# Whole hand-synchronised kernel: SSM scan and projection with layernorm, top-2 expert routing, split-fp16 expert FFN, final layernorm

A Trainium2 kernel in raw Bass, reviewed for correctness before it was run.

## The reference

~~~python
import numpy as np
import jax
import jax.numpy as jnp
def _softmax(x, axis=-1):
    return jax.nn.softmax(x, axis=axis)
def _gelu(x):
    return jax.nn.gelu(x, approximate=True)
def _silu(x):
    return jax.nn.silu(x)
def _sigmoid(x):
    return jax.nn.sigmoid(x)
def _layernorm(x, axis=-1, eps=1e-05):
    m = jnp.mean(x, axis=axis, keepdims=True)
    v = jnp.var(x, axis=axis, keepdims=True)
    return (x - m) / jnp.sqrt(v + eps)
def _scatter_add(tgt, idx, src, axis=0):
    return tgt.at[idx].add(src)
def _segment_sum(src, seg, n):
    return jax.ops.segment_sum(src, seg, n)
kernel_name = 'mk_seq_postln_d1_jaxref_r4_8f288c'
def setup_inputs(seed: int=0):
    np.random.seed(seed)
    _w = jnp.asarray
    def _L0_attn_setup():
        import jax, jax.numpy as jnp
        import numpy as np
        B, T, D = (8, 1024, 256)
        def _ssm_scan(a_bc, bx):
            def combine(e1, e2):
                a1, u1 = e1
                a2, u2 = e2
                return (a1 * a2, a2 * u1 + u2)
            _, y = jax.lax.associative_scan(combine, (a_bc, bx), axis=1)
            return y
        key = jax.random.key(seed)
        k_x, k_a, k_b, k_w, k_bo = jax.random.split(key, 5)
        x = jax.random.normal(k_x, (B, T, D), dtype=jnp.float32)
        a = jax.random.normal(k_a, (D,), dtype=jnp.float32) * 0.5
        b = jax.random.normal(k_b, (D,), dtype=jnp.float32)
        w_out = jax.random.normal(k_w, (D, D), dtype=jnp.float32) * (1.0 / np.sqrt(D))
        b_out = jax.random.normal(k_bo, (D,), dtype=jnp.float32) * 0.01
        return {'x': x, 'a': a, 'b': b, 'w_out': w_out, 'b_out': b_out}
    _L0_attn_in = _L0_attn_setup()
    def _L0_ffn_setup():
        import jax, jax.numpy as jnp
        import numpy as np
        N_EXPERTS = 8
        TOP_K = 2
        key = jax.random.key(seed)
        k1, k2, k3, k4 = jax.random.split(key, 4)
        B, T, C, H, E = (2, 512, 256, 1024, N_EXPERTS)
        x = jax.random.normal(k1, (B, T, C), dtype=jnp.float32)
        router_w = jax.random.normal(k2, (E, C), dtype=jnp.float32) * 0.02
        w1 = jax.random.normal(k3, (E, C, H), dtype=jnp.float32) * (1.0 / np.sqrt(C))
        w2 = jax.random.normal(k4, (E, H, C), dtype=jnp.float32) * (1.0 / np.sqrt(H))
        return {'x': x, 'router_w': router_w, 'w1': w1, 'w2': w2}
    _L0_ffn_in = _L0_ffn_setup()
    _d = {'L0_attn_x': _L0_attn_in['x'], 'L0_attn_a': _L0_attn_in['a'], 'L0_attn_b': _L0_attn_in['b'], 'L0_attn_w_out': _L0_attn_in['w_out'], 'L0_attn_b_out': _L0_attn_in['b_out'], 'L0_ffn_router_w': _L0_ffn_in['router_w'], 'L0_ffn_w1': _L0_ffn_in['w1'], 'L0_ffn_w2': _L0_ffn_in['w2']}
    _x0 = _d['L0_attn_x']
    _d['L0_attn_x'] = jax.random.normal(jax.random.fold_in(jax.random.key(seed), 1), (8, 512, 256), dtype=_x0.dtype)
    del _x0
    return _d
def reference(L0_attn_x, L0_attn_a, L0_attn_b, L0_attn_w_out, L0_attn_b_out, L0_ffn_router_w, L0_ffn_w1, L0_ffn_w2):
    def _L0_attn_ref(x, a, b, w_out, b_out):
        import jax, jax.numpy as jnp
        import numpy as np
        B, T, D = (8, 1024, 256)
        def _ssm_scan(a_bc, bx):
            def combine(e1, e2):
                a1, u1 = e1
                a2, u2 = e2
                return (a1 * a2, a2 * u1 + u2)
            _, y = jax.lax.associative_scan(combine, (a_bc, bx), axis=1)
            return y
        ah = jnp.tanh(a)
        bx = b * x
        a_bc = jnp.broadcast_to(ah, x.shape)
        y = _ssm_scan(a_bc, bx)
        return jnp.einsum('btd,ed->bte', y, w_out) + b_out
    def _L0_ffn_ref(x, router_w, w1, w2):
        import jax, jax.numpy as jnp
        import numpy as np
        N_EXPERTS = 8
        TOP_K = 2
        B, T, C = x.shape
        E = N_EXPERTS
        xf = x.reshape(-1, C)
        logits = jnp.einsum('nc,ec->ne', xf, router_w)
        probs = jax.nn.softmax(logits, axis=-1)
        top_w, top_i = jax.lax.top_k(probs, TOP_K)
        top_w = top_w / jnp.sum(top_w, axis=-1, keepdims=True)
        comb = jnp.einsum('nk,nke->ne', top_w, jax.nn.one_hot(top_i, E, dtype=xf.dtype))
        h = jax.nn.gelu(jnp.einsum('nc,ech->enh', xf, w1), approximate=False)
        y = jnp.einsum('enh,ehc->enc', h, w2)
        out = jnp.einsum('ne,enc->nc', comb, y)
        return out.reshape(B, T, C)
    x = L0_attn_x
    x = _layernorm(x + _L0_attn_ref(x, L0_attn_a, L0_attn_b, L0_attn_w_out, L0_attn_b_out), axis=-1)
    x = _layernorm(x + _L0_ffn_ref(x, L0_ffn_router_w, L0_ffn_w1, L0_ffn_w2), axis=-1)
    return x
_drawn_inputs = setup_inputs
def setup_inputs(seed=0):
    import zlib
    import numpy as np
    out = dict(_drawn_inputs(seed))
    spreads = {}
    factors = {}
    for name, (base, spread) in spreads.items():
        noise = np.random.default_rng([zlib.crc32(name.encode()), seed]).standard_normal(out[name].shape)
        drawn = base * np.exp(spread * noise) if base else spread * noise
        out[name] = jnp.asarray(drawn.astype(out[name].dtype))
    for name, factor in factors.items():
        out[name] = (out[name] * factor).astype(out[name].dtype)
    return out
~~~

## The kernel

A first version; none has passed the check yet.

The kernel runs the layer in three phases written directly for five engines, with the main loop of each phase software-pipelined by `skewed`. Phase one scans, projects, normalises and computes router logits, while the expert weights stream into `wbuf` and are squared to obtain a power-of-two scale. Routing turns the top-2 choices into 128-row expert tiles. Weights, activations and hidden values are each split into two fp16 parts, so that fp16 matmuls keep near-fp32 accuracy, and a last phase combines the two expert outputs and normalises.

~~~python
from contextlib import ExitStack
import concourse.bass as bass
from concourse import mybir
F32 = mybir.dt.float32
F16 = mybir.dt.float16
BF16 = mybir.dt.bfloat16
I32 = mybir.dt.int32
U32 = mybir.dt.uint32
ALU = mybir.AluOpType
ACT = mybir.ActivationFunctionType
AX = mybir.AxisListType
P = 128
EPS = 1e-5
XS = 2048.0
S_TOP = 16384.0
def later(c):
    return not isinstance(c, int) or c >= 2
def skewed(eng, n, stages):
    deepest = max(lag for lag, _ in stages)
    lo = deepest + 2 + (deepest % 2)
    hi = n - (n - lo) % 2
    def straight(steps):
        for s in steps:
            for lag, stage in stages:
                if 0 <= s - lag < n:
                    stage(s - lag, (s - lag) % 2, (s - lag) // 2)
    straight(range(lo))
    with eng.Fori(lo // 2, hi // 2) as i:
        for v in range(2):
            for lag, stage in stages:
                stage(i * 2 + (v - lag), (v - lag) % 2, i + (v - lag) // 2)
    straight(range(hi, n + deepest))
def build(nc, x, a, b, w_out, b_out, router_w, w1, w2, out, xh_rows, xs_rows, y_rows):
    B, S, D = x.shape
    E, _, H = w1.shape
    N = B * S
    NT = N // P
    DC = D // P
    HC = H // P
    K = 2
    CT = 2
    CH = CT * P
    NCH = N // CH
    NJ = (K * N - E) // P + E
    WE = DC * H
    assert S == 2 * CH and WE == HC * D and DC == 2 and NT * E <= 512
    x_c = x.rearrange("b (h k p) d -> (b h) p k d", h=2, p=P)
    out_c = out.rearrange("b (h k p) d -> (b h) p k d", h=2, p=P)
    xh_c = xh_rows.rearrange("(c k p) n -> c p k n", k=CT, p=P)
    xs_c = xs_rows.rearrange("(c k p) n -> c p k n", k=CT, p=P)
    y_c = y_rows.rearrange("(s c k p) n -> s c p k n", s=K, k=CT, p=P)
    w_c = [w1.rearrange("e (c p) h -> e p c h", p=P), w2.rearrange("e (c p) n -> e p c n", p=P)]
    with ExitStack() as ctx:
        def sb(name, shape, dt):
            return ctx.enter_context(nc.sbuf_tensor(name, shape, dt))
        def sem(name):
            return ctx.enter_context(nc.semaphore(name))
        def pair(name):
            return [sem(f"{name}{u}") for u in range(2)]
        bank = [ctx.enter_context(nc.psum_tensor(f"bank{i}", [P, 512], F32)) for i in range(8)]
        wbuf = [sb(f"wbuf{m}", [P, E + 1, WE], F32) for m in range(2)]
        spare = [w[:, 0, :] for w in wbuf]
        wpart = [w[:, :, :].rearrange("p e n -> p (e n)").bitcast(F16) for w in wbuf]
        def w16(m, e, off, n):
            return wpart[m][:, bass.ds(e * (2 * WE) + off, n)]
        ident = sb("ident", [P, P], F32)
        ident16 = sb("ident16", [P, P], F16)
        before16 = sb("before16", [P, P], F16)
        ones16 = sb("ones16", [P, P], F16)
        rev = sb("rev", [P, NT, E], F32)
        iota_r = sb("iota_r", [P, P], F32)
        keep = sb("keep", [P, E, NT], F32)
        tile_k = sb("tile_k", [P, E, NT], F32)
        code = sb("code", [P, NT], F32)
        iota_j = sb("iota_j", [P, NJ, E], F32)
        zero_e = sb("zero_e", [P, E], F32)
        one_e = sb("one_e", [P, E], F32)
        ab = sb("ab", [P, 2, DC], F32)
        th = sb("th", [P, DC], F32)
        decay = spare[1][:, 0:512].rearrange("p (c n) -> p c n", c=DC)
        bout = spare[1][:, 512:1024].rearrange("p (c n) -> p c n", c=CT)
        woT = spare[1][:, 1024:1536].rearrange("p (c n) -> p c n", c=DC)
        wo = spare[0][:, 0:512].rearrange("p (c n) -> p c n", c=DC)
        rw = spare[0][0:E, 512:512 + D]
        ones_ch = spare[0][:, 768:768 + CH]
        rwT = sb("rwT", [P, DC, E], F32)
        def ring(name, shape, dt):
            return [sb(f"{name}{u}", shape, dt) for u in range(2)]
        xin = ring("xin", [P, CT, D], F32)
        xpb = ring("xpb", [P, CT, D], F32)
        ybx = ring("ybx", [P, 2, DC, CH], F32)
        y = [v[:, 0] for v in ybx]
        bx = [v[:, 1] for v in ybx]
        res = ring("res", [P, CT, D], F32)
        xs = ring("xs", [P, CT, D], F32)
        xhl = ring("xhl", [P, CT, 2 * D], F16)
        xsT = ring("xsT", [P, DC * CH], F32)
        stats = ring("stats", [P, CT, 6], F32)
        mv = ring("mv", [P, CT, 2], F32)
        std = ring("std", [P, CT], F32)
        rstd = ring("rstd", [P, CT], F32)
        shift = ring("shift", [P, CT], F32)
        eps1 = sb("eps1", [P, 1], F32)
        eps2 = sb("eps2", [P, 1], F32)
        junk = spare[0][:, 1024:2048].bitcast(BF16)
        sq = sb("sq", [P, 2, E], F32)
        sqm = sb("sqm", [P, 2], F32)
        sqa = sb("sqa", [P, 2], F32)
        top = sb("top", [P, 2], F32)
        pow2 = sb("pow2", [P, 2], F32)
        ipow2 = sb("ipow2", [P, 2], F32)
        ws = sb("ws", [P, 2], F32)
        hs = sb("hs", [P, 1], F32)
        unz = sb("unz", [P, 1], F32)
        uny = sb("uny", [P, 1], F32)
        def rt(name, shape=(P, NT, E), dt=F32):
            return sb(name, list(shape), dt)
        lg, ex, pr = rt("lg"), rt("ex"), rt("pr")
        eq, oh1, oh2 = rt("eq"), rt("oh1"), rt("oh2")
        mx, sm, rs = rt("mx", (P, NT)), rt("sm", (P, NT)), rt("rs", (P, NT))
        p1, p2, k1 = rt("p1", (P, NT)), rt("p2", (P, NT)), rt("k1", (P, NT))
        wab = rt("wab", (P, K, NT))
        both = rt("both", (P, E, NT), F16)
        ptot, incl, slot = rt("ptot", (P, E, NT)), rt("incl", (P, E, NT)), rt("slot", (P, E, NT))
        cnt, nt, endt, base = rt("cnt", (P, E)), rt("nt", (P, E)), rt("endt", (P, E)), rt("base", (P, E))
        sl = rt("sl", (P, K, NT))
        sli, slr_i, slj_i = (rt(n, (P, K, NT), I32) for n in ("sli", "slr_i", "slj_i"))
        slr, slj = rt("slr", (P, K, NT)), rt("slj", (P, K, NT))
        past = rt("past", (1, NJ, E))
        expf = rt("expf", (1, NJ))
        expert = rt("expert", (1, NJ + 1), I32)
        row1h = [rt(f"row1h{i}", (P, P), F16) for i in range(4)]
        col1h = [rt(f"col1h{i}", (P, NJ), F16) for i in range(4)]
        v0, vs, va, vneg, vk = (rt(n, (P, NJ)) for n in ("v0", "vs", "va", "vneg", "vk"))
        tok = rt("tok", (P, NJ))
        src = rt("src", (P, NJ), U32)
        dst = rt("dst", (P, NJ), U32)
        isrc = ring("isrc", [P, 1], U32)
        idst = ring("idst", [P, 1], U32)
        xg = [v[:, 0] for v in xhl]
        xgT = [v[:, 1] for v in xhl]
        g = [v[:, :, :, :].rearrange("p s c n -> p (s c n)") for v in ybx]
        hh = [v[:, :].bitcast(F16) for v in xsT]
        hl = [v[:, :, :].rearrange("p k d -> p (k d)").bitcast(F16) for v in xpb]
        ys = [v[:, 0] for v in res]
        xf, yf0, yf1, rf, of = bx, xpb, xin, res, xs
        yf = [yf0, yf1]
        small_loaded = sem("small_loaded")
        consts_made = sem("consts_made")
        iota_made = sem("iota_made")
        th_ready = sem("th_ready")
        decay_ready = sem("decay_ready")
        param_T = sem("param_T")
        param_ready = sem("param_ready")
        x_loaded = pair("x_loaded")
        xT_done = sem("xT_done")
        bx_done = sem("bx_done")
        scan_done = sem("scan_done")
        proj_done = sem("proj_done")
        xpb_done = sem("xpb_done")
        add_done = sem("add_done")
        stat_done = sem("stat_done")
        mv_done = sem("mv_done")
        std_done = sem("std_done")
        rstd_done = sem("rstd_done")
        norm_done = sem("norm_done")
        hi_done = sem("hi_done")
        lo_done = sem("lo_done")
        xh_stored = pair("xh_stored")
        xs_stored = pair("xs_stored")
        t2_done = sem("t2_done")
        xsT_done = sem("xsT_done")
        logit_done = sem("logit_done")
        w_loaded = pair("w_loaded")
        sq_done = sem("sq_done")
        sqa_done = sem("sqa_done")
        top_done = sem("top_done")
        scales_ready = sem("scales_ready")
        whi_done = sem("whi_done")
        w_ready = sem("w_ready")
        dve_step = sem("dve_step")
        ex_in = sem("ex_in")
        ex_out = sem("ex_out")
        both_ready = sem("both_ready")
        rank_done = sem("rank_done")
        onehot_ready = sem("onehot_ready")
        onehot_used = sem("onehot_used")
        place_done = sem("place_done")
        route_ready = sem("route_ready")
        isrc_ready = sem("isrc_ready")
        idst_ready = sem("idst_ready")
        xg_loaded = pair("xg_loaded")
        xgT_done = sem("xgT_done")
        xgT_ready = sem("xgT_ready")
        up_done = sem("up_done")
        gelu_done = sem("gelu_done")
        hh_done = sem("hh_done")
        h_ready = sem("h_ready")
        down_done = sem("down_done")
        ys_ready = sem("ys_ready")
        y_stored = pair("y_stored")
        f_loaded = pair("f_loaded")
        f_half = sem("f_half")
        f_sum = sem("f_sum")
        f_stat = sem("f_stat")
        f_mv = sem("f_mv")
        f_std = sem("f_std")
        f_rstd = sem("f_rstd")
        f_out = sem("f_out")
        f_stored = pair("f_stored")
        block = ctx.enter_context(nc.Block())
        @block.sync
        def _(sp):
            def load_x(c, u, half):
                if later(c):
                    sp.wait_ge(xT_done, c - 1)
                    sp.wait_ge(xpb_done, c - 1)
                sp.dma_start(xin[u][:, :, :], x_c[bass.ds(c, 1)].rearrange("a p k d -> (a p) k d")
                             ).then_inc(x_loaded[u], 16)
            def store_x(c, u, half):
                sp.wait_ge(norm_done, c + 1)
                sp.dma_start(xs_c[bass.ds(c, 1)].rearrange("a p k n -> (a p) k n"), xs[u][:, :, :]
                             ).then_inc(xs_stored[u], 16)
                sp.wait_ge(hi_done, c + 1)
                sp.wait_ge(lo_done, c + 1)
                sp.dma_start(xh_c[bass.ds(c, 1)].rearrange("a p k n -> (a p) k n"), xhl[u][:, :, :]
                             ).then_inc(xh_stored[u], 16)
            for c in range(2):
                load_x(c, c, 0)
            with nc.allow_non_contiguous_dma(reason="two vectors, one element a partition"):
                sp.dma_start(ab[:, 0, :], a.rearrange("(c p) -> p c", p=P)).then_inc(small_loaded, 16)
                sp.dma_start(ab[:, 1, :], b.rearrange("(c p) -> p c", p=P)).then_inc(small_loaded, 16)
            sp.dma_start(wo[:, :, :], w_out.rearrange("(c p) d -> p c d", p=P)).then_inc(small_loaded, 16)
            sp.dma_start(rw[:, :], router_w).then_inc(small_loaded, 16)
            for k in range(CT):
                sp.dma_start(bout[:, k, :], b_out.partition_broadcast(P)).then_inc(small_loaded, 16)
            skewed(sp, NCH - 2, [(0, lambda c, u, half: load_x(c + 2, u, half + 1)),
                                 (2, store_x)])
            for c in range(NCH - 2, NCH):
                store_x(c, c % 2, c // 2)
            def load_f(c, u, half):
                if later(c):
                    sp.wait_ge(f_sum, CT * (c - 1))
                sp.dma_start(xf[u][:, :, :], xs_c[bass.ds(c, 1)].rearrange("a p k n -> (a p) k n")
                             ).then_inc(f_loaded[u], 16)
                for s in range(K):
                    sp.dma_start(yf[s][u][:, :, :],
                                 y_c[s, bass.ds(c, 1)].rearrange("a p k n -> (a p) k n")
                                 ).then_inc(f_loaded[u], 16)
            def store_f(c, u, half):
                sp.wait_ge(f_out, CT * (c + 1))
                sp.dma_start(out_c[bass.ds(c, 1)].rearrange("a p k d -> (a p) k d"), of[u][:, :, :]
                             ).then_inc(f_stored[u], 16)
            for u in range(2):
                sp.wait_ge(xs_stored[u], 16 * (NCH // 2))
                sp.wait_ge(y_stored[u], 16 * ((NJ + 1 - u) // 2))
            skewed(sp, NCH, [(0, load_f), (2, store_f)])
            for u in range(2):
                sp.wait_ge(f_stored[u], 16 * (NCH // 2))
        @block.gpsimd
        def _(pool):
            made = [0]
            def fill(ins):
                made[0] += 1
                ins.then_inc(iota_made, 1)
                pool.wait_ge(iota_made, made[0])
            nc.gpsimd.memset(ones_ch[:, :], 1.0)
            nc.gpsimd.memset(eps1[:, :], EPS / XS ** 2)
            nc.gpsimd.memset(eps2[:, :], EPS * XS ** 2)
            fill(nc.gpsimd.memset(ident[:, :], 0.0))
            fill(nc.gpsimd.affine_select(out=ident[:, :], in_=ident[:, :], compare_op=ALU.not_equal, fill=1.0,
                                         base=0, pattern=[[-1, P]], channel_multiplier=1))
            nc.gpsimd.tensor_copy(ident16[:, :], ident[:, :]).then_inc(consts_made, 1)
            def residual(c, u, half):
                pool.wait_ge(x_loaded[u], 16 * (half + 1))
                if later(c):
                    pool.wait_ge(add_done, c - 1)
                nc.gpsimd.tensor_tensor(xpb[u][:, :, :], xin[u][:, :, :], bout[:, :, :], ALU.add
                                        ).then_inc(xpb_done, 1)
            def low_part(c, u, half):
                pool.wait_ge(hi_done, c + 1)
                nc.gpsimd.tensor_tensor(xhl[u][:, :, D:2 * D], xs[u][:, :, :], xhl[u][:, :, 0:D], ALU.subtract
                                        ).then_inc(lo_done, 1)
            pool.wait_ge(small_loaded, 16 * 6)
            skewed(pool, NCH, [(0, residual), (3, low_part)])
            fill(nc.gpsimd.memset(ones16[:, :], 1.0))
            nc.gpsimd.affine_select(out=before16[:, :], in_=ones16[:, :], compare_op=ALU.is_gt, fill=0.0,
                                    base=0, pattern=[[1, P]], channel_multiplier=-1)
            nc.gpsimd.iota(rev[:, :, :], pattern=[[0, NT], [-1, E]], base=E, channel_multiplier=0,
                           allow_small_or_imprecise_dtypes=True)
            nc.gpsimd.iota(iota_r[:, :], pattern=[[1, P]], base=0, channel_multiplier=0,
                           allow_small_or_imprecise_dtypes=True)
            nc.gpsimd.iota(tile_k[:, :, :], pattern=[[0, E], [P, NT]], base=0, channel_multiplier=0,
                           allow_small_or_imprecise_dtypes=True)
            nc.gpsimd.iota(iota_j[:, :, :], pattern=[[1, NJ], [0, E]], base=0, channel_multiplier=0,
                           allow_small_or_imprecise_dtypes=True)
            nc.gpsimd.iota(code[:, 0:NT // 2], pattern=[[P, NT // 2]], base=1, channel_multiplier=1,
                           allow_small_or_imprecise_dtypes=True)
            nc.gpsimd.iota(code[:, NT // 2:NT], pattern=[[-P, NT // 2]], base=-1, channel_multiplier=-1,
                           allow_small_or_imprecise_dtypes=True)
            nc.gpsimd.memset(keep[:, :, 1:NT], 1.0)
            nc.gpsimd.memset(keep[:, :, 0:1], 0.0)
            nc.gpsimd.memset(one_e[:, :], 1.0)
            nc.gpsimd.memset(zero_e[:, :], 0.0).then_inc(consts_made, 1)
            pool.wait_ge(sqa_done, 1)
            nc.gpsimd.partition_all_reduce(sqa[:, :], sqm[:, :], P, bass.bass_isa.ReduceOp.max
                                           ).then_inc(sqa_done, 1)
            def gather(j, u, half):
                if later(j):
                    pool.wait_ge(xg_loaded[u], 16 * half)
                nc.gpsimd.tensor_copy(isrc[u][:, :], src[:, bass.ds(j, 1)]).then_inc(isrc_ready, 1)
                pool.wait_ge(isrc_ready, j + 1)
                if later(j):
                    pool.wait_ge(xgT_done, j - 1)
                nc.gpsimd.indirect_dma_start(
                    out=xg[u][:, :], out_offset=None, in_=xh_rows,
                    in_offset=bass.IndirectOffsetOnAxis(ap=isrc[u][:, 0:1], axis=0)).then_inc(xg_loaded[u], 16)
            def scatter(j, u, half):
                if later(j):
                    pool.wait_ge(y_stored[u], 16 * half)
                nc.gpsimd.tensor_copy(idst[u][:, :], dst[:, bass.ds(j, 1)]).then_inc(idst_ready, 1)
                pool.wait_ge(idst_ready, j + 1)
                pool.wait_ge(ys_ready, j + 1)
                nc.gpsimd.indirect_dma_start(
                    out=y_rows, out_offset=bass.IndirectOffsetOnAxis(ap=idst[u][:, 0:1], axis=0),
                    in_=ys[u][:, :], in_offset=None, bounds_check=K * N - 1, oob_is_err=False
                    ).then_inc(y_stored[u], 16)
            for u in range(2):
                pool.wait_ge(xh_stored[u], 16 * (NCH // 2))
            pool.wait_ge(route_ready, 1)
            skewed(pool, NJ, [(0, gather), (3, scatter)])
        @block.tensor
        def _(pe):
            def transpose_x(c, u, half):
                pe.wait_ge(x_loaded[u], 16 * (half + 1))
                if later(c):
                    pe.wait_ge(bx_done, c - 1)
                for dc in range(DC):
                    for k in range(CT):
                        last = pe.transpose(bank[u][:, dc * CH + k * P:dc * CH + (k + 1) * P],
                                            xin[u][:, k, dc * P:(dc + 1) * P], ident[:, :])
                last.then_inc(xT_done, 1)
            def project(c, u, half):
                pe.wait_ge(scan_done, c + 1)
                if later(c):
                    pe.wait_ge(add_done, c - 1)
                for k in range(CT):
                    for dc in range(DC):
                        last = pe.matmul(bank[2 + u][:, k * D:(k + 1) * D], y[u][:, dc, k * P:(k + 1) * P],
                                         woT[:, dc, :], start=(dc == 0), stop=(dc == DC - 1))
                last.then_inc(proj_done, 1)
            def transpose_xs(c, u, half):
                pe.wait_ge(norm_done, c + 1)
                if later(c):
                    pe.wait_ge(xsT_done, c - 1)
                for dc in range(DC):
                    for k in range(CT):
                        last = pe.transpose(bank[4 + u][:, dc * CH + k * P:dc * CH + (k + 1) * P],
                                            xs[u][:, k, dc * P:(dc + 1) * P], ident[:, :])
                last.then_inc(t2_done, 1)
            def logits(c, u, half):
                pe.wait_ge(xsT_done, c + 1)
                for k in range(CT):
                    for dc in range(DC):
                        last = pe.matmul(bank[6][:, bass.ds((c * CT + k) * E, E)],
                                         xsT[u][:, dc * CH + k * P:dc * CH + (k + 1) * P],
                                         rwT[:, dc, :], start=(dc == 0), stop=(dc == DC - 1))
                last.then_inc(logit_done, 1)
            pe.wait_ge(consts_made, 1)
            pe.wait_ge(small_loaded, 16 * 6)
            for dc in range(DC):
                for ec in range(DC):
                    pe.transpose(bank[7][:, dc * D + ec * P:dc * D + (ec + 1) * P],
                                 wo[:, ec, dc * P:(dc + 1) * P], ident[:, :])
                last = pe.transpose(bank[6][:, dc * E:(dc + 1) * E], rw[:, dc * P:(dc + 1) * P],
                                    ident[0:E, 0:E])
            last.then_inc(param_T, 1)
            pe.wait_ge(param_ready, 1)
            skewed(pe, NCH, [(0, transpose_x), (2, project), (4, transpose_xs), (5, logits)])
            pe.wait_ge(both_ready, 1)
            pe.wait_ge(consts_made, 2)
            both_v = both[:, :, :].rearrange("p e t -> p (e t)")
            pe.matmul(bank[5][:, 0:E * NT], before16[:, :], both_v, start=True, stop=True)
            pe.matmul(bank[4][:, 0:E * NT], ones16[:, :], both_v, start=True, stop=True).then_inc(rank_done, 1)
            for t in range(NT):
                for k in range(K):
                    n = t * K + k
                    pe.wait_ge(onehot_ready, n + 1)
                    pe.matmul(bank[k][:, 0:NJ], row1h[n % 4][:, :], col1h[n % 4][:, :],
                              start=(t == 0), stop=(t == NT - 1)).then_inc(onehot_used, 1)
            def transpose_g(j, u, half):
                pe.wait_ge(xg_loaded[u], 16 * (half + 1))
                if later(j):
                    pe.wait_ge(xgT_ready, j - 1)
                t16 = bank[4 + u][:, :].bitcast(F16)
                for q in range(4):
                    last = pe.transpose(t16[:, q * P:(q + 1) * P], xg[u][:, q * P:(q + 1) * P], ident16[:, :])
                last.then_inc(xgT_done, 1)
            def up(j, u, half):
                pe.wait_ge(xgT_ready, j + 1)
                e = pe.value_load(expert[0:1, bass.ds(j, 1)], min_val=0, max_val=E - 1)
                if later(j):
                    pe.wait_ge(gelu_done, 2 * (j - 1))
                hi, lo = xgT[u][:, 0:D], xgT[u][:, D:2 * D]
                for hc in range(HC):
                    o = bank[2 * u + hc // 4][:, (hc % 4) * P:(hc % 4 + 1) * P]
                    for dc in range(DC):
                        c = slice(dc * P, (dc + 1) * P)
                        w_hi = w16(0, e, dc * H + hc * P, P)
                        w_lo = w16(0, e, WE + dc * H + hc * P, P)
                        pe.matmul(o, w_hi, hi[:, c], start=(dc == 0), stop=False)
                        pe.matmul(o, w_hi, lo[:, c], start=False, stop=False)
                        last = pe.matmul(o, w_lo, hi[:, c], start=False, stop=(dc == DC - 1))
                    if hc % 4 == 3:
                        last.then_inc(up_done, 1)
            def down(j, u, half):
                e = pe.value_load(expert[0:1, bass.ds(j, 1)], min_val=0, max_val=E - 1)
                if later(j):
                    pe.wait_ge(ys_ready, j - 1)
                o = bank[6 + u][:, 0:D]
                for hc in range(HC):
                    if hc % 4 == 0:
                        pe.wait_ge(h_ready, 2 * j + hc // 4 + 1)
                    c = slice(hc * P, (hc + 1) * P)
                    w_hi = w16(1, e, hc * D, D)
                    w_lo = w16(1, e, WE + hc * D, D)
                    pe.matmul(o, hh[u][:, c], w_hi, start=(hc == 0), stop=False)
                    pe.matmul(o, hh[u][:, c], w_lo, start=False, stop=False)
                    last = pe.matmul(o, hl[u][:, c], w_hi, start=False, stop=(hc == HC - 1))
                last.then_inc(down_done, 1)
            pe.wait_ge(route_ready, 1)
            pe.wait_ge(w_ready, 2 * E)
            skewed(pe, NJ, [(0, transpose_g), (1, up), (2, down)])
        @block.scalar
        def _(act):
            def load_w(n):
                act.dma_start(wbuf[n % 2][:, bass.ds(n // 2 + 1, 1), :].rearrange("p a n -> p (a n)"),
                              w_c[n % 2][n // 2]).then_inc(w_loaded[n % 2], 16)
            def square_w(c, u, half):
                act.wait_ge(w_loaded[u], 16 * (half + 1))
                act.activation(junk[:, :], wbuf[u][:, bass.ds(half + 1, 1), :].rearrange("p a n -> p (a n)"),
                               ACT.Square, accum_out=sq[:, u, bass.ds(half, 1)]).then_inc(sq_done, 1)
            def load_weights(c, u, half):
                dstv = wbuf[u][:, bass.ds(half + 1, 1), :].rearrange("p a (c n) -> p (a c) n", c=w_c[u].shape[2])
                act.dma_start(dstv, w_c[u][bass.ds(half, 1)].rearrange("a p c n -> (a p) c n")
                              ).then_inc(w_loaded[u], 16)
            def scale_b(c, u, half):
                act.wait_ge(xT_done, c + 1)
                if later(c):
                    act.wait_ge(scan_done, c - 1)
                for dc in range(DC):
                    last = act.activation(bx[u][:, dc, :], bank[u][:, dc * CH:(dc + 1) * CH], ACT.Copy,
                                          scale=ab[:, 1, dc:dc + 1])
                last.then_inc(bx_done, 1)
            def deviation(c, u, half):
                act.wait_ge(mv_done, c + 1)
                if later(c):
                    act.wait_ge(rstd_done, c - 1)
                act.activation(std[u][:, :], mv[u][:, :, 1], ACT.Sqrt, bias=eps1[:, 0:1], scale=XS ** -2
                               ).then_inc(std_done, 1)
            def high_part(c, u, half):
                act.wait_ge(norm_done, c + 1)
                if later(c):
                    act.wait_ge(xh_stored[u], 16 * half)
                    act.wait_ge(lo_done, c - 1)
                act.activation(xhl[u][:, :, 0:D], xs[u][:, :, :], ACT.Copy).then_inc(hi_done, 1)
            def copy_xsT(c, u, half):
                act.wait_ge(t2_done, c + 1)
                if later(c):
                    act.wait_ge(logit_done, c - 1)
                act.activation(xsT[u][:, :], bank[4 + u][:, :], ACT.Copy).then_inc(xsT_done, 1)
            act.wait_ge(small_loaded, 16 * 6)
            act.activation(th[:, :], ab[:, 0, :], ACT.Tanh).then_inc(th_ready, 1)
            act.wait_ge(param_T, 1)
            act.activation(rwT[:, :, :].rearrange("p c e -> p (c e)"), bank[6][:, 0:DC * E], ACT.Copy)
            act.activation(woT[:, :, :].rearrange("p c e -> p (c e)"), bank[7][:, :], ACT.Copy
                           ).then_inc(param_ready, 1)
            act.wait_ge(consts_made, 1)
            skewed(act, NCH, [(0, load_weights), (0, scale_b), (3, deviation), (4, high_part), (4, copy_xsT),
                              (3, square_w)])
            act.wait_ge(sqa_done, 2)
            act.activation(top[:, :], sqa[:, :], ACT.Sqrt).then_inc(top_done, 1)
            act.wait_ge(ex_in, 1)
            act.activation(ex[:, :, :], ex[:, :, :], ACT.Exp, scale=1.0 / XS).then_inc(ex_out, 1)
            act.wait_ge(scales_ready, 1)
            for e in range(E):
                for m in range(2):
                    n = 2 * e + m
                    if e:
                        act.wait_ge(w_ready, n - 1)
                    act.activation(w16(m, e, 0, WE), wbuf[m][:, e + 1, :], ACT.Copy, scale=ws[:, m:m + 1]
                                   ).then_inc(whi_done, 1)
            def gelu(j, u, half):
                for q in range(2):
                    act.wait_ge(up_done, 2 * j + q + 1)
                    if later(j):
                        act.wait_ge(h_ready, 2 * (j - 1))
                    act.activation(g[u][:, q * 512:(q + 1) * 512], bank[2 * u + q][:, :], ACT.Gelu,
                                   scale=unz[:, 0:1]).then_inc(gelu_done, 1)
            def copy_y(j, u, half):
                act.wait_ge(down_done, j + 1)
                if later(j):
                    act.wait_ge(y_stored[u], 16 * half)
                act.activation(ys[u][:, :], bank[6 + u][:, 0:D], ACT.Copy).then_inc(ys_ready, 1)
            skewed(act, NJ, [(0, gelu), (1, copy_y)])
            def f_deviation(c, u, half):
                act.wait_ge(f_mv, c + 1)
                if later(c):
                    act.wait_ge(f_rstd, 2 * (c - 1))
                act.activation(std[u][:, :], mv[u][:, :, 1], ACT.Sqrt, bias=eps2[:, 0:1]).then_inc(f_std, 1)
            def f_apply(c, u, half):
                act.wait_ge(f_rstd, 2 * (c + 1))
                if later(c):
                    act.wait_ge(f_stored[u], 16 * half)
                for k in range(CT):
                    act.activation(of[u][:, k, :], rf[u][:, k, :], ACT.Identity, bias=shift[u][:, k:k + 1],
                                   scale=rstd[u][:, k:k + 1]).then_inc(f_out, 1)
            skewed(act, NCH, [(0, f_deviation), (1, f_apply)])
        @block.vector
        def _(dve):
            def scan(c, u, half):
                dve.wait_ge(bx_done, c + 1)
                if later(c):
                    dve.wait_ge(proj_done, c - 1)
                if u == 1:
                    dve.wait_ge(scan_done, c)
                for dc in range(DC):
                    last = dve.tensor_tensor_scan(
                        out=y[u][:, dc, :], data0=decay[:, dc, :], data1=bx[u][:, dc, :],
                        initial=0.0 if u == 0 else y[0][:, dc, CH - 1:CH], op0=ALU.mult, op1=ALU.add)
                last.then_inc(scan_done, 1)
            def add(c, u, half):
                dve.wait_ge(proj_done, c + 1)
                dve.wait_ge(xpb_done, c + 1)
                dve.tensor_tensor(res[u][:, :, :].rearrange("p k d -> p (k d)"), bank[2 + u][:, :],
                                  xpb[u][:, :, :].rearrange("p k d -> p (k d)"), ALU.add).then_inc(add_done, 1)
            def statistics(c, u, half):
                dve.wait_ge(add_done, c + 1)
                for k in range(CT):
                    last = dve.bn_stats(stats[u][:, k, :], res[u][:, k, :])
                last.then_inc(stat_done, 1)
                dve.wait_ge(stat_done, c + 1)
                for k in range(CT):
                    last = dve.bn_aggr(mv[u][:, k, :], stats[u][:, k, :])
                last.then_inc(mv_done, 1)
            def normalise(c, u, half):
                dve.wait_ge(std_done, c + 1)
                dve.reciprocal(rstd[u][:, :], std[u][:, :]).then_inc(rstd_done, 1)
                if later(c):
                    dve.wait_ge(xs_stored[u], 16 * half)
                    dve.wait_ge(t2_done, c - 1)
                    dve.wait_ge(hi_done, c - 1)
                    dve.wait_ge(lo_done, c - 1)
                dve.wait_ge(rstd_done, c + 1)
                for k in range(CT):
                    last = dve.tensor_scalar(xs[u][:, k, :], res[u][:, k, :], mv[u][:, k, 0:1],
                                             rstd[u][:, k:k + 1], ALU.subtract, ALU.mult)
                last.then_inc(norm_done, 1)
            dve.wait_ge(th_ready, 1)
            dve.wait_ge(consts_made, 1)
            for dc in range(DC):
                last = dve.tensor_scalar(decay[:, dc, :], ones_ch[:, :], th[:, dc:dc + 1], None, ALU.mult)
            last.then_inc(decay_ready, 1)
            dve.wait_ge(decay_ready, 1)
            skewed(dve, NCH, [(1, scan), (2, add), (3, normalise), (2, statistics)])
            step = [0]
            def link(ins):
                step[0] += 1
                ins.then_inc(dve_step, 1)
                dve.wait_ge(dve_step, step[0])
            def over_e(v):
                return v[:, :].unsqueeze(2).to_broadcast([P, NT, E])
            def over_t(v):
                return v[:, :].unsqueeze(2).to_broadcast([P, E, NT])
            def te(v):
                return v[:, :, :].rearrange("p e t -> p t e")
            dve.wait_ge(sq_done, 2 * E)
            dve.tensor_reduce(sqm[:, :], sq[:, :, :], AX.X, ALU.max).then_inc(sqa_done, 1)
            dve.wait_ge(logit_done, NCH)
            dve.wait_ge(consts_made, 2)
            link(dve.tensor_copy(lg[:, :, :].rearrange("p t e -> p (t e)"), bank[6][:, 0:NT * E]))
            link(dve.tensor_reduce(mx[:, :], lg[:, :, :], AX.X, ALU.max))
            dve.tensor_tensor(ex[:, :, :], lg[:, :, :], over_e(mx), ALU.subtract).then_inc(ex_in, 1)
            dve.wait_ge(top_done, 1)
            link(dve.tensor_scalar(top[:, :], top[:, :], 2.0 ** -40, None, ALU.max))
            link(dve.tensor_scalar(pow2[:, :].bitcast(I32), top[:, :].bitcast(I32), 0x7F800000, None,
                                   ALU.bitwise_and))
            link(dve.reciprocal(ipow2[:, :], pow2[:, :]))
            link(dve.tensor_scalar(ws[:, :], ipow2[:, :], S_TOP, None, ALU.mult))
            dve.tensor_scalar(unz[:, :], pow2[:, 0:1], 1.0 / (S_TOP * XS), None, ALU.mult)
            link(dve.tensor_scalar(hs[:, :], ipow2[:, 0:1], S_TOP / 256, None, ALU.mult))
            dve.scalar_tensor_tensor(out=uny[:, :], in0=pow2[:, 0:1], scalar=256 * XS / S_TOP ** 2,
                                     in1=pow2[:, 1:2], op0=ALU.mult, op1=ALU.mult).then_inc(scales_ready, 1)
            dve.wait_ge(ex_out, 1)
            link(dve.tensor_reduce(sm[:, :], ex[:, :, :], AX.X, ALU.add))
            link(dve.reciprocal(rs[:, :], sm[:, :]))
            link(dve.tensor_tensor(pr[:, :, :], ex[:, :, :], over_e(rs), ALU.mult))
            link(dve.tensor_reduce(p1[:, :], pr[:, :, :], AX.X, ALU.max))
            link(dve.tensor_tensor(eq[:, :, :], pr[:, :, :], over_e(p1), ALU.is_equal))
            link(dve.tensor_tensor(eq[:, :, :], eq[:, :, :], rev[:, :, :], ALU.mult))
            link(dve.tensor_reduce(k1[:, :], eq[:, :, :], AX.X, ALU.max))
            link(dve.tensor_tensor(oh1[:, :, :], rev[:, :, :], over_e(k1), ALU.is_equal))
            link(dve.scalar_tensor_tensor(out=pr[:, :, :], in0=oh1[:, :, :], scalar=-4.0, in1=pr[:, :, :],
                                          op0=ALU.mult, op1=ALU.add))
            link(dve.tensor_reduce(p2[:, :], pr[:, :, :], AX.X, ALU.max))
            link(dve.tensor_tensor(eq[:, :, :], pr[:, :, :], over_e(p2), ALU.is_equal))
            link(dve.tensor_tensor(eq[:, :, :], eq[:, :, :], rev[:, :, :], ALU.mult))
            link(dve.tensor_reduce(k1[:, :], eq[:, :, :], AX.X, ALU.max))
            link(dve.tensor_tensor(oh2[:, :, :], rev[:, :, :], over_e(k1), ALU.is_equal))
            dve.tensor_tensor(te(both), oh1[:, :, :], oh2[:, :, :], ALU.add).then_inc(both_ready, 1)
            link(dve.tensor_tensor(sm[:, :], p1[:, :], p2[:, :], ALU.add))
            link(dve.reciprocal(rs[:, :], sm[:, :]))
            link(dve.tensor_scalar(rs[:, :], rs[:, :], uny[:, 0:1], None, ALU.mult))
            dve.tensor_tensor(wab[:, 0, :], p1[:, :], rs[:, :], ALU.mult)
            dve.tensor_tensor(wab[:, 1, :], p2[:, :], rs[:, :], ALU.mult)
            dve.wait_ge(rank_done, 1)
            link(dve.tensor_copy(ptot[:, :, :].rearrange("p e t -> p (e t)"), bank[4][:, 0:E * NT]))
            link(dve.tensor_tensor_scan(out=incl[:, :, :].rearrange("p e t -> p (e t)"),
                                        data0=keep[:, :, :].rearrange("p e t -> p (e t)"),
                                        data1=ptot[:, :, :].rearrange("p e t -> p (e t)"),
                                        initial=0.0, op0=ALU.mult, op1=ALU.add))
            link(dve.tensor_copy(cnt[:, :], incl[:, :, NT - 1]))
            link(dve.tensor_tensor(slot[:, :, :], tile_k[:, :, :], over_t(cnt), ALU.is_lt))
            link(dve.tensor_reduce(nt[:, :], slot[:, :, :], AX.X, ALU.add))
            link(dve.tensor_tensor_scan(out=endt[:, :], data0=one_e[:, :], data1=nt[:, :], initial=0.0,
                                        op0=ALU.mult, op1=ALU.add))
            link(dve.tensor_tensor(base[:, :], endt[:, :], nt[:, :], ALU.subtract))
            link(dve.tensor_scalar(base[:, :], base[:, :], float(P), None, ALU.mult))
            link(dve.tensor_tensor(incl[:, :, :], incl[:, :, :], ptot[:, :, :], ALU.subtract))
            link(dve.tensor_tensor(incl[:, :, :], incl[:, :, :], over_t(base), ALU.add))
            link(dve.tensor_tensor(slot[:, :, :].rearrange("p e t -> p (e t)"), bank[5][:, 0:E * NT],
                                   incl[:, :, :].rearrange("p e t -> p (e t)"), ALU.add))
            dve.tensor_tensor(eq[:, :, :], oh1[:, :, :], te(slot), ALU.mult)
            link(dve.tensor_tensor(ex[:, :, :], oh2[:, :, :], te(slot), ALU.mult))
            dve.tensor_reduce(sl[:, 0, :], eq[:, :, :], AX.X, ALU.add)
            link(dve.tensor_reduce(sl[:, 1, :], ex[:, :, :], AX.X, ALU.add))
            link(dve.tensor_copy(sli[:, :, :], sl[:, :, :]))
            dve.tensor_scalar(slr_i[:, :, :], sli[:, :, :], P - 1, None, ALU.bitwise_and)
            link(dve.tensor_scalar(slj_i[:, :, :], sli[:, :, :], 7, None, ALU.logical_shift_right))
            dve.tensor_copy(slr[:, :, :], slr_i[:, :, :])
            link(dve.tensor_copy(slj[:, :, :], slj_i[:, :, :]))
            for t in range(NT):
                for k in range(K):
                    n = t * K + k
                    if n >= 4:
                        dve.wait_ge(onehot_used, n - 3)
                    dve.tensor_scalar(row1h[n % 4][:, :], iota_r[:, :], slr[:, k, t:t + 1], None, ALU.is_equal)
                    dve.tensor_scalar(col1h[n % 4][:, :], iota_r[:, 0:NJ], slj[:, k, t:t + 1],
                                      code[:, t:t + 1], ALU.is_equal, ALU.mult).then_inc(onehot_ready, 1)
            link(dve.tensor_tensor(past[:, :, :], iota_j[0:1, :, :],
                                   endt[0:1, :].unsqueeze(1).to_broadcast([1, NJ, E]), ALU.is_ge))
            link(dve.tensor_reduce(expf[:, :], past[:, :, :], AX.X, ALU.add))
            dve.tensor_scalar(expert[:, 0:NJ], expf[:, :], float(E - 1), None, ALU.min)
            dve.wait_ge(onehot_used, NT * K)
            link(dve.tensor_copy(v0[:, :], bank[0][:, 0:NJ]))
            dve.tensor_tensor(vs[:, :], bank[1][:, 0:NJ], v0[:, :], ALU.add)
            link(dve.tensor_scalar(vk[:, :], bank[1][:, 0:NJ], 0.0, float(N), ALU.not_equal, ALU.mult))
            link(dve.tensor_scalar(vneg[:, :], vs[:, :], 0.0, float(N // 2), ALU.is_lt, ALU.mult))
            dve.tensor_scalar(v0[:, :], vs[:, :], 0.0, 4.0 * N, ALU.is_equal, ALU.mult)
            link(dve.scalar_tensor_tensor(out=va[:, :], in0=vs[:, :], scalar=-1.0, in1=vs[:, :],
                                          op0=ALU.mult, op1=ALU.max))
            link(dve.tensor_tensor(va[:, :], va[:, :], vneg[:, :], ALU.add))
            link(dve.tensor_scalar(tok[:, :], va[:, :], -1.0, 0.0, ALU.add, ALU.max))
            dve.tensor_copy(src[:, :], tok[:, :])
            link(dve.tensor_tensor(tok[:, :], tok[:, :], vk[:, :], ALU.add))
            link(dve.tensor_tensor(tok[:, :], tok[:, :], v0[:, :], ALU.add))
            dve.tensor_copy(dst[:, :], tok[:, :]).then_inc(route_ready, 1)
            for e in range(E):
                for m in range(2):
                    dve.wait_ge(whi_done, 2 * e + m + 1)
                    dve.scalar_tensor_tensor(out=w16(m, e, WE, WE), in0=wbuf[m][:, e + 1, :],
                                             scalar=ws[:, m:m + 1], in1=w16(m, e, 0, WE),
                                             op0=ALU.mult, op1=ALU.subtract).then_inc(w_ready, 1)
            def columns(j, u, half):
                dve.wait_ge(xgT_done, j + 1)
                if later(j):
                    dve.wait_ge(up_done, 2 * (j - 1))
                dve.tensor_copy(xgT[u][:, :], bank[4 + u][:, :].bitcast(F16)[:, 0:2 * D]).then_inc(xgT_ready, 1)
            def split(j, u, half):
                if later(j):
                    dve.wait_ge(down_done, j - 1)
                for q in range(2):
                    c = slice(q * 512, (q + 1) * 512)
                    dve.wait_ge(gelu_done, 2 * j + q + 1)
                    dve.tensor_scalar(hh[u][:, c], g[u][:, c], hs[:, 0:1], None, ALU.mult).then_inc(hh_done, 1)
                    dve.wait_ge(hh_done, 2 * j + q + 1)
                    dve.scalar_tensor_tensor(out=hl[u][:, c], in0=g[u][:, c], scalar=hs[:, 0:1],
                                             in1=hh[u][:, c], op0=ALU.mult, op1=ALU.subtract
                                             ).then_inc(h_ready, 1)
            skewed(dve, NJ, [(0, columns), (1, split)])
            def f_first(c, u, half):
                dve.wait_ge(f_loaded[u], 48 * (half + 1))
                if later(c):
                    dve.wait_ge(f_out, CT * (c - 1))
                for s in range(K):
                    for k in range(CT):
                        last = dve.scalar_tensor_tensor(
                            out=rf[u][:, k, :], in0=yf[s][u][:, k, :], scalar=wab[:, s, bass.ds(c * CT + k, 1)],
                            in1=xf[u][:, k, :] if s == 0 else rf[u][:, k, :], op0=ALU.mult, op1=ALU.add)
                        last.then_inc(f_sum if s else f_half, 1)
                    if s == 0:
                        dve.wait_ge(f_half, CT * (c + 1))
                dve.wait_ge(f_sum, CT * (c + 1))
                for k in range(CT):
                    last = dve.bn_stats(stats[u][:, k, :], rf[u][:, k, :])
                last.then_inc(f_stat, 1)
                dve.wait_ge(f_stat, c + 1)
                for k in range(CT):
                    last = dve.bn_aggr(mv[u][:, k, :], stats[u][:, k, :])
                last.then_inc(f_mv, 1)
            def f_second(c, u, half):
                dve.wait_ge(f_std, c + 1)
                if later(c):
                    dve.wait_ge(f_out, CT * (c - 1))
                dve.reciprocal(rstd[u][:, :], std[u][:, :]).then_inc(f_rstd, 1)
                dve.wait_ge(f_rstd, 2 * c + 1)
                dve.scalar_tensor_tensor(out=shift[u][:, :], in0=mv[u][:, :, 0], scalar=-1.0, in1=rstd[u][:, :],
                                         op0=ALU.mult, op1=ALU.mult).then_inc(f_rstd, 1)
            skewed(dve, NCH, [(0, f_first), (1, f_second)])
_INS = ["L0_attn_x", "L0_attn_a", "L0_attn_b", "L0_attn_w_out", "L0_attn_b_out", "L0_ffn_router_w", "L0_ffn_w1",
        "L0_ffn_w2"]
def kernel(**inputs):
    import numpy as np
    import concourse.bacc as bacc
    from concourse.bass_utils import run_bass_kernel_spmd
    nc = bacc.Bacc("TRN2", target_bir_lowering=False, num_devices=1)
    arrays, args = {}, []
    for name in _INS:
        v = np.ascontiguousarray(inputs[name])
        arrays[name] = v
        args.append(nc.dram_tensor(name, v.shape, mybir.dt.from_np(v.dtype), kind="ExternalInput").ap())
    B, S, D = inputs["L0_attn_x"].shape
    args.append(nc.dram_tensor("out", (B, S, D), F32, kind="ExternalOutput").ap())
    args.append(nc.dram_tensor("xh_rows", (B * S, 2 * D), F16, kind="Internal").ap())
    args.append(nc.dram_tensor("xs_rows", (B * S, D), F32, kind="Internal").ap())
    args.append(nc.dram_tensor("y_rows", (2 * B * S, D), F32, kind="Internal").ap())
    build(nc, *args)
    r = run_bass_kernel_spmd(nc, [arrays], core_ids=[0])
    return r.results[0]["out"]
~~~

## The check

The check is the build for the chip, then a run in the instruction-level simulator with its race detector on. The run must end, and the outputs must be finite and agree with the reference within bounds. The ways it can end:

A. it passes
B. a data race: two accesses to the same memory (SBUF, PSUM or DRAM) that nothing orders, a PSUM bank conflict among them
C. a semaphore race: a wait that different increments can meet, or an increment or clear that is not ordered with a wait and can change what the wait sees
D. deadlock or hang: instructions wait on each other for ever, whether the build finds the cycle, the simulator stops, or the run times out
E. NaN or inf turns up in an output or on the way
F. wrong values: finite, but they differ from the reference by more than the check allows
G. a read of memory that was never written or still holds another tile's data, or an access out of bounds
H. the build refuses the kernel: no space, an operand or instruction that the hardware rules do not allow, or a check of the builder such as low-precision accumulation
I. the chip stops the program with an error

## The review, before the run

Sizes: N=4096, NT=32, NCH=16, NJ=71, WE=2048. SBUF comes to about 208,000 bytes per partition, of which `wbuf` takes 147,456. That fits within 208 KiB with some 5 KB left. All eight PSUM banks are taken, and about 71 semaphores are used.

**Pipelines.** `lo` is always even and at least deepest+2, so traced indices are never below 2. The index, parity and half formulas agree with the straight part. Following normalise(c) back through deviation, high_part, low_part, store_x and load_x reaches only earlier steps. The expert loop closes the same way: gelu(s) needs up(s), which needs columns(s), which needs up(s-2). No cycle found.

**Phase-one buffers.** `xin` reload waits on `xT_done` and `xpb_done`. `xs` rewrite waits on `xs_stored`, `t2_done`, `hi_done` and `lo_done`. Banks 0–5 each wait for their reader two trips back. Logits fill disjoint columns of bank 6 in groups that finish one at a time. Safe.

**Weights in place.** The fp16 parts of expert e overwrite slot e, which holds fp32 expert e-1. `act.wait_ge(w_ready, n - 1)` is exactly the DVE read of (e-1, m). Slot 0 (`decay`, `bout`, `woT`, `junk`) is dead by `scales_ready`, because DVE has passed `logit_done` and `sq_done`. Safe.

**Routing.** Codes reach ±2048, exact in fp16. Empty slots get dst 16384, above the bound 8191, and src 0. Every (token, k) row of `y_rows` is written. DVE read-after-write pairs are covered by `link` or by a later link in order. If scatters are judged by whole tensor, j and j+1 would overlap, but their real rows are disjoint.

**Numerics.** Scaled weights stay below 32768. `unz`, `hs` and `uny` cancel the scales, and both epsilons match XS. Safe.

**DMA semaphores.**
- `x_loaded`, `xs_stored`, `xh_stored`, `xg_loaded`, `y_stored` and `f_stored` have at most one transfer in flight per semaphore, because buffer reuse forces the wait.
- `small_loaded` is waited for at its full 96.
- `f_loaded` is waited for at all three transfers, and the next trio is held by `f_sum`.

**`w_loaded` is the exception.** Each weight has its own slot, so `load_weights` contains no wait at all. ACT's stage list has `(0, load_weights)` and `(3, square_w)`. By the time square_w(0) runs in step 3, ACT has issued loads 0, 1, 2 and 3. Loads 0 and 2 both increment `w_loaded[0]`; loads 1 and 3 both increment `w_loaded[1]`.

square_w(0) executes `act.wait_ge(w_loaded[u], 16 * (half + 1))`, that is ≥16, while up to 32 may arrive. Increments from load 2 can help meet a wait meant for load 0. Every later trip up to 13 has the same shape: waiting for 16(h+1) with load h+1 already outstanding. Only the last wait, 128 for half 7, needs every increment.

The Trainium skill's DMA page says that transfers on one queue are not ordered at completion, that two in flight on one semaphore can fill each other's count, and that each in-flight slot needs its own semaphore. Nothing else orders load h before the Square read of slot h+1, so the read rests on an ambiguous count. A FIFO simulation would give right values, but a race detector should object to the wait.

Two cures would work: a semaphore per weight load still in flight, or holding load c+2 until square_w(c) has passed its wait.

Least trust: `load_weights` and `square_w` sharing `w_loaded`. The remaining doubt is whether the detector takes one queue's DMAs as ordered. Smaller doubts are builder limits on dynamic operands and the indirect scatters.

A 25%, B 8%, C 48%, D 3%, E 1%, F 4%, G 3%, H 7%, I 1%.

Forecast: C.

## The result

The version failed with a semaphore race.

~~~text
SemaphoreRace: Activation (I-3710) waits for semaphore $129 w_loaded0 >= 16, which can be met by Activation (I-3689) (incremented it to 16) and also by Activation (I-3697) (incremented it to 32): on hardware the wait may pass after either.
~~~

## The repair

A later version passed the same check. Against the failing version:

~~~diff
--- before.py
+++ after.py
@@ -208,6 +208,10 @@
         f_rstd = sem("f_rstd")
         f_out = sem("f_out")
         f_stored = pair("f_stored")
+        def apart(eng, semaphore, value):
+            eng.wait_ge(semaphore, value)
+            eng.sem_inc(passed, 1)
+        passed = sem("passed")
         block = ctx.enter_context(nc.Block())
         @block.sync
         def _(sp):
@@ -307,20 +311,20 @@
                                            ).then_inc(sqa_done, 1)
             def gather(j, u, half):
                 if later(j):
-                    pool.wait_ge(xg_loaded[u], 16 * half)
+                    apart(pool, xg_loaded[u], 16 * half)
                 nc.gpsimd.tensor_copy(isrc[u][:, :], src[:, bass.ds(j, 1)]).then_inc(isrc_ready, 1)
                 pool.wait_ge(isrc_ready, j + 1)
                 if later(j):
-                    pool.wait_ge(xgT_done, j - 1)
+                    apart(pool, xgT_done, j - 1)
                 nc.gpsimd.indirect_dma_start(
                     out=xg[u][:, :], out_offset=None, in_=xh_rows,
                     in_offset=bass.IndirectOffsetOnAxis(ap=isrc[u][:, 0:1], axis=0)).then_inc(xg_loaded[u], 16)
             def scatter(j, u, half):
                 if later(j):
-                    pool.wait_ge(y_stored[u], 16 * half)
+                    apart(pool, y_stored[u], 16 * half)
                 nc.gpsimd.tensor_copy(idst[u][:, :], dst[:, bass.ds(j, 1)]).then_inc(idst_ready, 1)
                 pool.wait_ge(idst_ready, j + 1)
-                pool.wait_ge(ys_ready, j + 1)
+                apart(pool, ys_ready, j + 1)
                 nc.gpsimd.indirect_dma_start(
                     out=y_rows, out_offset=bass.IndirectOffsetOnAxis(ap=idst[u][:, 0:1], axis=0),
                     in_=ys[u][:, :], in_offset=None, bounds_check=K * N - 1, oob_is_err=False
@@ -438,6 +442,7 @@
                               w_c[n % 2][n // 2]).then_inc(w_loaded[n % 2], 16)
             def square_w(c, u, half):
                 act.wait_ge(w_loaded[u], 16 * (half + 1))
+                act.wait_ge(sq_done, c)
                 act.activation(junk[:, :], wbuf[u][:, bass.ds(half + 1, 1), :].rearrange("p a n -> p (a n)"),
                                ACT.Square, accum_out=sq[:, u, bass.ds(half, 1)]).then_inc(sq_done, 1)
             def load_weights(c, u, half):
@@ -476,8 +481,8 @@
             act.activation(woT[:, :, :].rearrange("p c e -> p (c e)"), bank[7][:, :], ACT.Copy
                            ).then_inc(param_ready, 1)
             act.wait_ge(consts_made, 1)
-            skewed(act, NCH, [(0, load_weights), (0, scale_b), (3, deviation), (4, high_part), (4, copy_xsT),
-                              (3, square_w)])
+            skewed(act, NCH, [(0, scale_b), (3, deviation), (4, high_part), (4, copy_xsT),
+                              (2, square_w), (0, load_weights)])
             act.wait_ge(sqa_done, 2)
             act.activation(top[:, :], sqa[:, :], ACT.Sqrt).then_inc(top_done, 1)
             act.wait_ge(ex_in, 1)
@@ -539,7 +544,7 @@
                 for k in range(CT):
                     last = dve.bn_stats(stats[u][:, k, :], res[u][:, k, :])
                 last.then_inc(stat_done, 1)
-                dve.wait_ge(stat_done, c + 1)
+                apart(dve, stat_done, c + 1)
                 for k in range(CT):
                     last = dve.bn_aggr(mv[u][:, k, :], stats[u][:, k, :])
                 last.then_inc(mv_done, 1)
@@ -704,7 +709,7 @@
                 for k in range(CT):
                     last = dve.bn_stats(stats[u][:, k, :], rf[u][:, k, :])
                 last.then_inc(f_stat, 1)
-                dve.wait_ge(f_stat, c + 1)
+                apart(dve, f_stat, c + 1)
                 for k in range(CT):
                     last = dve.bn_aggr(mv[u][:, k, :], stats[u][:, k, :])
                 last.then_inc(f_mv, 1)
~~~

## Which parts matter

Each of these was run through the same check:

- the repair without its part at lines 310 to 310 (from `pool.wait_ge(xg_loaded[u], 16 * half)`) of the failing version: passed the check
- the repair without its part at lines 314 to 323 (from `pool.wait_ge(xgT_done, j - 1)`) of the failing version: passed the check
- the repair without its part at lines 542 to 707 (from `dve.wait_ge(stat_done, c + 1)`) of the failing version: passed the check
- only the part of the repair at lines 479 to 480 (from `skewed(act, NCH, [(0, load_weights), (0, scale_b), (3, deviation), (4,`) of the failing version: failed with a data race ("RaceCondition: Single-core race (core 0) / WRITE(wbuf0) without proper synchronization with prior op WRITE(wbuf0) which is Activation instruction #12, but this WRITE is only synchronized with Activation instructions through #8. / Prior Instruction I-3702 : ACT Activation wait:S[w_loaded0]>=16 out=[dt.bfloat16@wbuf0_set+2048:[[36864, 128], [1, 2048]], dt.float32@sq_set:[[16, 128], [1, 1]]] in=[dt.float32@wbuf0_set+2048:[[18432, 128], [1, 2048]], 0, 1, 0] func=ActivationFunctionType.Square  update:S[sq_done]++1")
- the repair without its part at lines 441 to 441 (from `act.activation(junk[:, :], wbuf[u][:, bass.ds(half + 1, 1), :].rearran`) of the failing version: failed with a data race ("RaceCondition: Single-core race (core 0) / WRITE(wbuf0) without proper synchronization with prior op WRITE(wbuf0) which is Activation instruction #12, but this WRITE is only synchronized with Activation instructions through #8. / Prior Instruction I-3732 : ACT Activation wait:S[w_loaded0]>=16 out=[dt.bfloat16@wbuf0_set+2048:[[36864, 128], [1, 2048]], dt.float32@sq_set:[[16, 128], [1, 1]]] in=[dt.float32@wbuf0_set+2048:[[18432, 128], [1, 2048]], 0, 1, 0] func=ActivationFunctionType.Square  update:S[sq_done]++1")
- only the part of the repair at lines 211 to 211 (from `block = ctx.enter_context(nc.Block())`) of the failing version: failed with a semaphore race, as before

## Why

The fault is in ACT's stage list for phase one: `(0, load_weights)` comes first and `(3, square_w)` last. `load_weights` contains no wait, so only this order and the two lags limit how many loads are in flight.

**The order of events.** In step s, ACT issues load s and later runs square_w(s-3). Steps 0 to 3 therefore issue loads 0, 1, 2 and 3 before square_w(0) reaches `act.wait_ge(w_loaded[u], 16 * (half + 1))`. For u = 0 and half = 0, that wait is `w_loaded0 >= 16`.

Loads 0 and 2 both carry `.then_inc(w_loaded[u], 16)` on `w_loaded0`. Load 0 is the first increment, to 16, and load 2 the second, to 32. These are I-3689 and I-3697 in the message, and I-3710 is the Square that waits. Nothing orders load 2's increment after the wait, so either load may satisfy it. The pattern repeats on both semaphores up to trip 13. Trips 14 and 15 have no later load outstanding.

**What removes it.** The new list runs `(2, square_w)` and then, last, `(0, load_weights)`. In step c+2, ACT passes the wait of square_w(c) before it issues load c+2, so each `w_loaded` semaphore has at most one load in flight. By count, both halves of this edit are needed. With lag 3, load c+2 is already out in step c+2. With lag 2 but loads first, load c+2 goes out just before the wait. Neither half was run alone.

The run with only this part no longer reports the semaphore race, though it stops early; the full repair, which contains this part, passes. By the code this is a true cure, because the count now has a single meaning.

**The second fault.** That same run stops at a data race on `wbuf0`. Every Square writes its full result to `junk`, which is `spare[0][:, 1024:2048]`, and nothing orders one Square after another.

The prior instruction reads `wbuf0` from float 2048, which is slot 1, so it is square_w(0). In the new order ACT's instructions up to it are three parameter activations, scale_b(0) (two), load 0, scale_b(1) (two), load 1, scale_b(2) (two), then the Square. With DMAs counted, that makes it #12 and the end of scale_b(1) #8. In step 3, ACT has learned through `scan_done >= 2` that scale_b(1) has finished, which fits "through #8". The only ACT write to `wbuf0` in that step is square_w(1)'s `junk`.

The line `act.wait_ge(sq_done, c)` orders the Squares. The repair without it fails with the same race, so this line is necessary. The repair without the reorder was not run; by the count above, the reorder is needed too. In the failing version the semaphore race at the first Square stopped the run before a second Square could be judged.

**Lines that play no part in the reported fault.** The definition of `passed` and `apart` alone leaves the semaphore race as before. The three groups of `apart` calls (at line 310, at 314 to 323, and at 542 to 707) can each be left out and the check still passes.

Leaving out all `apart` calls at once, keeping only the reorder and the `sq_done` wait, is not run. The evidence therefore does not settle whether some of them are needed together, nor what `apart` guards against.

## On a chip

The semaphore race could do harm: the Trainium skill's DMA page states that engine completions of a later DMA can fill the count of an earlier one on a shared semaphore, and reports stale data from this on trn2. By the code, the damage would be a Square over bytes not yet landed, hence a wrong sum in `sq` and perhaps a wrong scale; the later fp16 conversion reads landed weights, since the last wait of 128 on each semaphore needs every load. The `junk` overlap would do no harm by the code, because nothing reads `junk`.

## The review in hindsight

The forecast was right, and the deciding step was the count of loads issued before the first Square: "By the time square_w(0) runs in step 3, ACT has issued loads 0, 1, 2 and 3." With the sentences that follow it, it gave the semaphore, the threshold and the two loads that the message then showed.

The runs show one gap. The review wrote "Two cures would work", which holds for the fault it named; its second cure, "holding load c+2 until square_w(c) has passed its wait", is what the reorder does. But the run with only that part then failed with a data race on `wbuf0`, which the review had not foreseen.

The review had dealt with `junk` only as "dead by `scales_ready`". It checked the scratch against later users of slot 0 and never one Square against the next. The line `act.activation(junk[:, :], ...` has one destination for all 16 trips, and no wait on `sq_done` stood on ACT. Reading those two facts together would have pointed to the second race before any run.

## What to carry to other kernels

In a software-pipelined loop, count for each DMA semaphore how many transfers are issued before each wait on it; the order of stages within a step counts as much as their lags. Distinct destination buffers do not make a shared semaphore safe. A discarded output of an instruction run for its accumulator is still a write: if every trip uses the same scratch, check what orders one trip after the next, since here the race detector refused two such writes even on one engine. After finding one fault, look past it, because the check stops at the first.
